# A change to a kernel

A Trainium2 kernel in Tile. Each change is traced through the code before it is run; then its result is given, and at the end why.

## The kernel

This version passes the check below. Parts that the changes do not touch are left out, as marked.

~~~python
from contextlib import ExitStack
import concourse.bass as bass
import concourse.tile as tile
from concourse import mybir
from concourse._compat import with_exitstack
F32 = mybir.dt.float32
F32R = mybir.dt.float32r
BF = mybir.dt.bfloat16
F8 = mybir.dt.float8e4
I32 = mybir.dt.int32
AF = mybir.ActivationFunctionType
ALU = mybir.AluOpType
# ... lines 13 to 15 left out
P = 128
# ... lines 17 to 34 left out
):
    nc = tc.nc
    N, F = x.shape
    NT = (N + P - 1) // P
# ... lines 39 to 41 left out
    NS = F // P
    HALF = NT // 2
    FW = F // 2
    assert F == 512 and NT % 2 == 0 and N < NP and NT < 32
    IW = HALF * P
    NA = (HALF + 1) // 2
    WA, WB = NA * P, IW - NA * P
    CUTS = ((0, WA // 2), (WA // 2, WA), (WA, WA + WB // 2), (WA + WB // 2, IW))
    assert WA // 2 <= 512
    PIECES = (0, 48, 72, 32)
    EARLY = 10
    QUADS = [(s, min(4, HALF - s)) for s in range(0, HALF, 4)]
# ... lines 54 to 56 left out
    qp = ctx.enter_context(tc.tile_pool(name="q", bufs=2, space=PSUM))
    ident = const.tile([P, P], F32, name="ident")
# ... lines 59 to 76 left out
    eps = const.tile([P, 1], F32, name="eps")
# ... lines 78 to 83 left out
    c1w = const.tile([P, 2, 2, 4], F32, name="c1w")
# ... lines 85 to 94 left out
    rec = const.tile([P, NT, 8], F32, name="rec")
# ... lines 96 to 101 left out
    mask_at = []
# ... lines 103 to 125 left out
        mv = pool.tile([P, 4, 2], F32, name="mv")
        rs = pool.tile([P, 4, 2], F32, name="rs")
# ... lines 128 to 140 left out
        H, D = layer.H, layer.D
        ys, xs, steps = [], [], []
        def load():
            for t in range(t0, t0 + n):
                xr = xpool.tile([P, F], F32, name="xr", tag="hb") if xpool else \
                    pool.tile([P, F], F32, name="xr", bufs=xbufs)
# ... lines 147 to 151 left out
        def divide(s):
            h = ys[s]
            ins = nc.vector.tensor_tensor(h.rearrange("p (h d) -> p h d", h=H), h.rearrange("p (h d) -> p h d", h=H),
                                          rec[:, t0 + s, :H].rearrange("p (h e) -> p h e", e=1).to_broadcast([P, H, D]),
                                          op=ALU.mult)
            if pinned and t0 > 2:
                tc.keep_in_program_order(ins)
            if layer.elu:
                e = pool.tile([P, F], F32, name="e", bufs=ebufs)
                ins = nc.scalar.activation(e, h, AF.Exp)
                if pinned and layer.li == 2 and (t0, s) == (2, 0):
                    tc.keep_in_program_order(ins)
                xs.append(e)
# ... lines 165 to 180 left out
        ys, steps = finish_steps(*a)
# ... lines 182 to 184 left out
    class Layer:
# ... lines 186 to 196 left out
            self.rc = pool.tile([P, NT, H], F32, name="rc")
            self.qc = pool.tile([P, NT, H], F32, name="qc")
            self.sc = pool.tile([P, NT, H], F32, name="sc")
            self.bi = pool.tile([P, NT, H], F32, name="bi")
        def piece_columns(self, pool):
            HS = self.HS
            self.sden = pool.tile([P, NT, 88 * HS], BF, name="sden")
            nc.gpsimd.memset(self.sden, 0.0)
            self.sm = pool.tile([P, NT, 32 * HS], BF, name="sm")
# ... lines 206 to 211 left out
                pt = ps.tile([P, FC, P], F32, name="pt")
# ... lines 213 to 217 left out
        def project2(self, pool, bank, wsb, xT, t):
            H, D = self.H, self.D
# ... lines 220 to 235 left out
        def mean(self, pool, bank, wsb):
# ... lines 237 to 239 left out
            for e in range(2):
                pm = bank(e)
                for c in range(FC):
                    nc.tensor.matmul(pm[:, :FW], xm[:, c:c + 1].to_broadcast([P, P]), wsb[:, c, e, :FW],
                                     start=c == 0, stop=c == FC - 1)
                nc.scalar.mul(ms[:, e * FW:(e + 1) * FW], pm[:, :FW], 1.0 / N)
            nc.sync.dma_start(out=self.vd[NP - 1:NP, :], in_=ms[0:1, :])
# ... lines 247 to 253 stand in the diff
            def clamp():
                ins = nc.vector.tensor_scalar(rc, rc, RCLAMP, -RCLAMP, op0=ALU.min, op1=ALU.max)
                if pinned:
                    tc.keep_in_program_order(ins)
                nc.scalar.activation(rc, rc, AF.Exp, scale=ALPHA - 1.0)
            def quad(s0, n):
                t0 = half * HALF + s0
                pr = qp.tile([P, 4 * P], F32, name="pr", tag="q")
                for s in range(n):
                    nc.tensor.transpose(pr[:H, s * P:(s + 1) * P], self.rc[:, t0 + s, :], ident)
                rr = pool.tile([H, 4 * P], F32, name="rr", tag=tag, bufs=bufs)
                nc.scalar.copy(rr[:, :n * P], pr[:H, :n * P])
                nc.sync.dma_start(out=self.rd[:, t0 * P:(t0 + n) * P], in_=rr[:, :n * P])
            def scales():
                nc.scalar.activation(qc, qc, AF.Exp, scale=1.0 - ALPHA)
                nc.vector.tensor_scalar(sc.bitcast(I32), qc.bitcast(I32), 0x7F800000, None,
                                        op0=ALU.bitwise_and)
# ... lines 271 to 304 stand in the diff
            return [r_]
        def wide_rows(self, ring, u):
            r_ = ring.pop(0)
            ring.append(r_)
            r_ = r_[0].tile([P, 2, IW], F32, name=r_[1])
            if u.wide:
                nc.gpsimd.dma_start(out=r_.rearrange("p k i -> p (k i)"), in_=self.rd[u.h:u.h + 1, :].to_broadcast([P, NP]))
            else:
                for k in range(2):
# ... lines 314 to 319 stand in the diff
            i0 = half * IW
            heads = list(range(s * HS, (s + 1) * HS))
            rb, self.first_rows = self.first_rows or self.rows(rp, half, s), None
            started, self.started = self.started, {}
            po = [po_p.tile([P, 512], F32, name=f"po{c}") for c in range(4)]
            if s == 0:
                self.pd = [po_p.tile([P, 512], F32, name=f"pd{c}") for c in range(2)]
                self.seen = set()
            pd, seen = self.pd, self.seen
            def den(j0, ys):
                def go(c, j, k, e, lhsT, rhs, w_, last):
                    kk = 2 * e + (k if HS == 2 else j % 2)
# ... lines 332 to 339 left out
                if s == (j0 // 2 % NS if HS == 2 else 0):
                    for j, c, k, e in order:
                        a_, w_ = part(c, e)
                        go(c, j0 + j, k, e, self.sm[:, j0 + j, 32 * k:32 * k + 32],
                           mask_at[0](j0 + j, i0 + a_, w_), w_, False)
                o = PIECES[s] - 8 * s
                for j, c, k, e in order:
                    a_, w_ = part(c, e)
# ... lines 348 to 371 stand in the diff
                    for k in range(HS):
                        nc.tensor.matmul(po[c][k * D:(k + 1) * D, :z - a_], vj[:, j % 2, k * D:(k + 1) * D],
                                         ts[k][:, a_:z], start=j == 0, stop=j == NT - 1)
                late.append(ys)
                if j % 4 == 0 and j > 0:
                    for j_ in (j - 4, j - 2):
                        den(j_, [late.pop(0), late.pop(0)])
                if background:
                    background.pop(0)()
                if aside:
                    aside.pop(0)()
            if ending:
# ... lines 384 to 390 stand in the diff
            by_dma = HS == 1 and not final
            for c, (a_, z) in enumerate(CUTS):
                if by_dma:
                    nc.vector.transpose(ob[:, a_:z], po[c][:, :z - a_])
                elif c or HS == 2:
                    nc.scalar.copy(ob[:, a_:z], po[c][:, :z - a_])
                else:
                    nc.vector.tensor_copy(ob[:, a_:z], po[c][:, :z - a_])
            start(1)
            t0 = half * HALF
            def transposed(s0, n):
                pt = qp.tile([P, 4, P], F32, name="pt", tag="q")
                for q in range(n):
                    nc.tensor.transpose(pt[:, q, :], ob[:, (s0 + q) * P:(s0 + q + 1) * P], ident)
                if final:
                    return final(s, s0, n, pt)
                if HS == 2 and half == 1 and s == NS - 1 and n < 4:
                    hb = vp.tile([P, n, P], F32, name="hb", tag="vj")
                elif HS == 2 and half == 1 and s == NS - 1 and s0 >= 8:
                    hb = sp.tile([P, 4, P], F32, name="hb", tag="db", bufs=1)
                else:
                    hb = sp.tile([P, 4, P], F32, name="hb")
                nc.scalar.copy(hb[:, :n], pt[:, :n])
                nc.sync.dma_start(out=hd[(t0 + s0) * P:(t0 + s0 + n) * P, s * P:(s + 1) * P]
                                  .rearrange("(t p) f -> p t f", p=P), in_=hb[:, :n])
# ... lines 416 to 431 left out
            db = sp.tile([P, WA], F32, name="db", bufs=1)
# ... lines 433 to 451 left out
                def place(eng=nc.gpsimd):
                    pes = yp.tile([P, HALF, 2, 2, NS], F32, name="pes", tag="y")
                    held.append(pes)
                    for kk in range(4):
                        q0, nq = (0, NA) if kk < 2 else (NA, HALF - NA)
                        src = dd[32 * kk:32 * kk + 32, :4 * nq].rearrange("i (q m) x -> m i q x", m=4)
                        for m in range(4):
                            ins = eng.dma_start(out=pes[32 * m:32 * m + 32, q0:q0 + nq, kk % 2]
                                                .rearrange("p q o s -> p q (o s)"), in_=src[m])
                            if end and kk + m == 0:
                                tc.keep_in_program_order(ins)
# ... lines 463 to 487 left out
            def sums():
                pe = po[0][:, :2 * HALF * H].rearrange("p (q o h) -> p q o h", q=HALF, o=2) if final else \
                    qp.tile([P, HALF, 2, H], F32, name="pe", tag="q")
                held.append(pe)
                for q in range(HALF):
                    e = int(q >= NA)
                    cc = c1[:, :, 8 * e:8 * e + 8] if HS == 2 else c1w[:, :, e, :]
                    nc.tensor.matmul(pe[:, q, :, :], db[:, (q - e * NA) * P:(q - e * NA + 1) * P], cc,
                                     start=True, stop=True)
            def reciprocals():
                pv = held[0].rearrange("p t o (k s) -> p t o k s", k=HS)
                for k in range(HS):
                    ins = nc.vector.tensor_tensor(r_[:, :, k, ss], pv[:, :, 0, k, ss], rc[:, :, k, ss], op=ALU.mult)
                    if HS == 2:
# ... lines 502 to 518 stand in the diff
                    tc.tile_pool(name="at_s", bufs=2, reuse_waits="tile") as sp, \
                    tc.tile_pool(name="at_po", bufs=1, space=PSUM, reuse_waits="tile") as po_p:
                pools = (tp, yp, vp, rp, sp, po_p)
                jobs = []
                aside = list(aside)
                self.started = {}
                units = [(half, s) for half in range(2) for s in range(NS)] + [None]
                for n, (half, s) in enumerate(units[:-1]):
                    if extra:
# ... lines 528 to 535 stand in the diff
                    f()
    class Unit:
        def __init__(self, group, pos, of, half=None, head=None):
            self.group, self.pos, self.of = group, pos, of
            self.wide, self.half, self.h = half is None, half, head
            self.slot = head // 2
            self.parity = head % 2
            self.first, self.last = pos == 0, pos == of - 1
# ... lines 544 to 552 left out
    def unit8(self, pools, n, ring, background, aside, ending=None):
        tp, yp, vp, sp, po_p = pools
        u = UNITS[n]
        D = self.D
        rb, self.first_rows = self.first_rows or self.wide_rows(ring, u), None
        po = [po_p.tile([P, 512], F32, name=f"po{c}") for c in range(4)]
# ... lines 559 to 564 left out
        pd, seen = self.pd, self.seen
        f0 = u.h * D
        FV = D if u.wide else 2 * D
# ... lines 568 to 586 left out
        def weights(j, t, y, k):
            if u.wide:
                h, to, yo, ro, m = u.h, *(a.rearrange("p k i -> p (k i)") for a in (t, y, rb)), mask_at[0](j, 0, NP)
            else:
                h, to, yo, ro, m = u.h + k, t[:, k, :], y[:, k, :], rb[:, k, :], mask_at[0](j, u.base(k), IW)
            nc.vector.scalar_tensor_tensor(to, ro, self.qc[:, j, h:h + 1], m, op0=ALU.max, op1=ALU.mult)
            nc.scalar.activation(yo, to, AF.Sigmoid, bias=self.bi[:, j, h:h + 1],
                                 scale=self.sc[:, j, h:h + 1], saturate=False)
        made = {}
        late = []
        for j in range(NT):
            if j % 2 == 0:
                vj = vp.tile([P, 2, FV], F32, name="vj")
# ... lines 600 to 623 left out
        ob = sp.tile([P, IW], F32, name="ob", bufs=1)
        for c, (a_, z) in enumerate(CUTS):
            nc.scalar.copy(ob[:, a_:z], po[c][:, :z - a_])
        def transposed(s0, n_):
            pt = qp.tile([P, 4, P], F32, name="pt", tag="q")
            for q in range(n_):
                nc.tensor.transpose(pt[:, q, :], ob[:, (s0 + q) * P:(s0 + q + 1) * P], ident)
            if end and n_ < 4:
                hb = vp.tile([P, n_, P], F32, name="hb", tag="vj")
            elif end and s0 >= 8:
                hb = sp.tile([P, 4, P], F32, name="hb", tag="db", bufs=1)
            else:
                hb = sp.tile([P, 4, P], F32, name="hb")
            nc.scalar.copy(hb[:, :n_], pt[:, :n_])
            for k in range(2 if u.wide else 1):
                w_ = D if u.wide else 2 * D
                r0 = u.base(k) + s0 * P
                nc.sync.dma_start(out=hd[r0:r0 + n_ * P, f0:f0 + w_].rearrange("(t p) f -> p t f", p=P),
                                  in_=hb[:, :n_, k * w_:(k + 1) * w_])
        nothing = lambda: None
        jobs = [nothing, nothing]
        for s0, n_ in QUADS:
# ... lines 646 to 648 left out
        slots = slice(1, NS) if u.wide else slice(0, 1)
# ... lines 650 to 652 left out
        db = sp.tile([P, WA], F32, name="db", bufs=1)
# ... lines 654 to 659 left out
            def sums():
                pe = qp.tile([P, HALF, 2, 2 * NS], F32, name="pe", tag="q")
                held.append(pe)
                for q in range(HALF):
                    e = int(q >= NA)
                    nb = WB // 2 // P
                    x_ = q * P if not e else (q - NA) // nb * (WA // 2) + (q - NA) % nb * P
                    nc.tensor.matmul(pe[:, q, :, :], db[:, x_:x_ + P], c1[:, :, 8 * e:8 * e + 8], start=True, stop=True)
# ... lines 668 to 702 left out
        held = []
        def place(pool):
            pes = pool.tile([P, HALF, 2, 2, NS], F32, name="pes", tag="pes", bufs=1)
            held.append(pes)
            for kk in range(4):
                q0, nq = (0, NA) if kk < 2 else (NA, HALF - NA)
                src = dd[32 * kk:32 * kk + 32, :4 * nq].rearrange("i (q m) x -> m i q x", m=4)
                for m in range(4):
                    ins = nc.sync.dma_start(out=pes[32 * m:32 * m + 32, q0:q0 + nq, kk % 2]
                                            .rearrange("p q o s -> p q (o s)"), in_=src[m])
                    if kk + m == 0:
                        tc.keep_in_program_order(ins)
# ... lines 715 to 727 left out
        self.late = [place, lambda pool: finish_sums()]
        return jobs
    def attention8(self, ring, extra, aside, ending):
        with tc.tile_pool(name="at_t", bufs=3, reuse_waits="tile") as tp, \
                tc.tile_pool(name="at_y", bufs=3, reuse_waits="tile") as yp, \
                tc.tile_pool(name="at_v", bufs=3, reuse_waits="tile") as vp, \
                tc.tile_pool(name="at_s", bufs=2, reuse_waits="tile") as sp, \
                tc.tile_pool(name="at_po", bufs=1, space=PSUM, reuse_waits="tile") as po_p:
# ... lines 736 to 747 left out
        i0 = q * QW
# ... lines 749 to 755 left out
        i0 = q * QW
# ... lines 757 to 761 left out
    def mask_steps(pool, pieces, lag, on_act, pinned, ahead=0):
        held = []
        def step(k):
            if k < len(pieces):
                held.append(mask_load(pool, *pieces[k], nc.scalar if k < ahead else nc.sync))
            if k >= lag:
                ins = mask_set(held[k - lag], *pieces[k - lag], on_act=(k - lag) in on_act)
                if pinned:
                    tc.keep_in_program_order(ins)
                held[k - lag] = None
        return [lambda k=k: step(k) for k in range(len(pieces) + lag)]
    def count_jobs(pool, half):
        jobs = []
        for s0, n in QUADS:
# ... lines 776 to 784 left out
            def none(i0=i0, w_=w_, held=held):
                ct = pool.tile([P, 4 * P], BF, name="ct", tag="hb")
                nc.scalar.copy(ct[:, :w_], held["p"][:, :w_])
                pn = qp.tile([P, 4 * P], F32, name="pn", tag="q")
                nc.tensor.matmul(pn[:, :w_], below, ct[:, :w_], start=True, stop=True)
                nc.vector.tensor_scalar(ct[:, :w_], pn[:, :w_], 128.0, None, op0=ALU.min)
                nc.sync.dma_start(out=ctd[:, i0:i0 + w_], in_=ct[:NT + 1, :w_])
                nb = pool.tile([P, 4 * P], F8, name="nb", tag="hb")
                nc.vector.tensor_scalar(nb[:, :w_], ct[:, :w_], 0.0, None, op0=ALU.is_equal, saturate=False)
                nc.sync.dma_start(out=mask0[P - 1:P, NT - 1, i0:i0 + w_], in_=nb[NT:NT + 1, :w_])
# ... lines 795 to 801 stand in the diff
        def start(self):
            self.early = self.pools.enter_context(tc.tile_pool(name="mk_a", bufs=1, side="right", reuse_waits="tile"))
            self.tiles = {j: self.early.tile([P, NP], F8, name=f"mk{j}") for j in range(self.FIRST)}
        def rest(self):
            pool = self.pools.enter_context(tc.tile_pool(name="mk_b", bufs=1, reuse_waits="tile"))
            for j in range(self.FIRST, NT):
                self.tiles[j] = pool.tile([P, NP], F8, name=f"mk{j}")
        def load(self, j, half, eng=nc.sync):
            hs = slice(half * IW, (half + 1) * IW)
            ins = eng.dma_start(out=self.tiles[j][:, hs], in_=md[j * P:(j + 1) * P, hs])
# ... lines 812 to 815 left out
    mask_tiles = MaskTiles()
    def sage(first, first_pool, xin, prev, nxt, wsrc, dst, ring):
# ... lines 818 to 821 left out
        RING, AHEAD, FIRST = 16, 8, 8
        with tc.tile_pool(name="sg_z", bufs=1, reuse_waits="tile") as zp, \
                tc.tile_pool(name="sg_k", bufs=1, reuse_waits="tile") as kpa, \
                tc.tile_pool(name="sg_m", bufs=2, reuse_waits="tile") as mbp, \
                tc.tile_pool(name="sg_c", bufs=3, reuse_waits="tile") as cyp:
# ... lines 827 to 874 left out
            with tc.tile_pool(name="sa_w", bufs=1, reuse_waits="tile") as wp, \
                    tc.tile_pool(name="sa", bufs=2, reuse_waits="tile") as fp, \
                    tc.tile_pool(name="sa_t", bufs=2, reuse_waits="tile") as sp, \
# ... lines 878 to 883 left out
                    pt = ps.tile([P, FC, P], F32, name="pt")
# ... lines 885 to 915 left out
                        pt = ps.tile([P, FC, P], F32, name="pt")
# ... lines 917 to 945 left out
            with tc.tile_pool(name="sb_w", bufs=1, reuse_waits="tile") as wp, \
                    tc.tile_pool(name="sb_k", bufs=1, reuse_waits="tile") as kpb, \
                    tc.tile_pool(name="sb", bufs=1, reuse_waits="tile") as sp, \
                    tc.tile_pool(name="sb_ps", bufs=1, space=PSUM, reuse_waits="tile") as ps, \
                    tc.tile_pool(name="sb_pk", bufs=1, space=PSUM, reuse_waits="tile") as pkp:
# ... lines 951 to 978 left out
                for b in range(len(blocks)):
                    t0, i0 = blocks[b]
                    for s in range(G):
# ... lines 982 to 993 left out
                        if t0 + s == 0:
                            tc.keep_in_program_order(nc.vector.tensor_copy(
                                wsb[:, :, :, FW:], wa[nxt.li].rearrange("p c (e h) -> p c e h", e=2)))
                        y = output(acc, t0 + s)
                        held = {}
                        def job1(y=y, t=t0 + s, held=held):
                            held["xT"] = nxt.project1(sp, ps, y, t, t < NT - 2)
                        def job2(t=t0 + s, held=held):
# ... lines 1002 to 1007 stand in the diff
                            mask_tiles.load(j, 0, nc.gpsimd)
                        nxt.first_rows = nxt.wide_rows(ring, UNITS[0])
                while jobs:
                    jobs.pop(0)()
                nxt.mean(sp, bank, wsb)
    def third(first):
        with tc.tile_pool(name="col3", bufs=1) as cp:
            rp = mask_tiles.early.tile([P, 2, IW], F32, name="rba")
            L3.columns(cp)
            L3.more_columns(cp)
            sums = ExitStack()
            L3.piece_columns(sums.enter_context(tc.tile_pool(name="more3", bufs=1, side="right")))
            with tc.tile_pool(name="p_w", bufs=1, reuse_waits="tile") as wp, \
                    tc.tile_pool(name="p", bufs=3, reuse_waits="tile") as pp, \
                    tc.tile_pool(name="p_f", bufs=2, reuse_waits="tile") as fp, \
                    tc.tile_pool(name="p_ps", bufs=2, space=PSUM, reuse_waits="tile") as ps:
# ... lines 1024 to 1038 left out
                for t0 in range(0, NT, 2):
                    ys = ahead
# ... lines 1041 to 1043 left out
                    for s, y in enumerate(ys):
                        t = t0 + s
                        store_tile(x3, y, t, nc.sync)
                        xT = L3.project1(pp, ps, y, t)
                        if s == 0 and groups:
                            ahead, steps = groups.pop(0)
                            for f in steps:
                                f()
                        if pend:
                            L3.project2(pp, bank, wsb, *pend)
                        pend = (xT, t)
# ... lines 1055 to 1061 stand in the diff
                L3.project2(pp, bank, wsb, *pend)
                L3.mean(pp, bank, wsb)
            with tc.tile_pool(name="f3", bufs=2) as fp, tc.tile_pool(name="f4", bufs=1) as gp:
                g = gp.tile([P, HALF, F], F32, name="g")
                st = gp.tile([P, HALF, 2, 6], F32, name="st4")
                mv = gp.tile([P, HALF, 2], F32, name="mv4")
                rs = gp.tile([P, HALF, 2], F32, name="rs4")
                FB = F - P
# ... lines 1070 to 1072 left out
                def later(s):
                    jobs = []
                    if s == 0:
                        jobs += [none] * 12
                        for t0 in range(0, HALF, 2):
                            ys, steps = finish_steps(fp, x3, L3, t0, min(2, HALF - t0), 2, together=True)
# ... lines 1079 to 1094 left out
                def first_slots(q0, n):
                    y = g[:, q0:q0 + n, :2 * P]
                    xe = []
                    def divide():
                        xr = fp.tile([P, 2, 2 * P], F32, name="xr")
                        nc.gpsimd.dma_start(out=xr[:, :n], in_=x3[(HALF + q0) * P:(HALF + q0 + n) * P, :2 * P]
                                            .rearrange("(q p) f -> p q f", p=P))
                        for q in range(q0, q0 + n):
                            yq = g[:, q, :2 * P].rearrange("p (h d) -> p h d", d=P)
                            nc.vector.tensor_tensor(yq, yq, rec[:, HALF + q, :2].rearrange("p (h e) -> p h e", e=1)
                                                    .to_broadcast([P, 2, P]), op=ALU.mult)
                        e = fp.tile([P, 2, 2 * P], F32, name="e")
                        nc.scalar.activation(e[:, :n], y, AF.Exp)
                        xe.extend((xr, e))
                    def add():
                        xr, e = xe
                        nc.vector.scalar_tensor_tensor(xr[:, :n], e[:, :n], 1.0, xr[:, :n], op0=ALU.min, op1=ALU.add)
                        nc.vector.scalar_tensor_tensor(y, y, 0.0, xr[:, :n], op0=ALU.max, op1=ALU.add)
                    return [divide, add]
                def final(s, q0, n, pt):
                    qs = slice(q0, q0 + n)
                    if s < 2:
# ... lines 1117 to 1171 stand in the diff
        layer.sm1 = a.rearrange("p c x -> p (c x)")[:, :4 * HALF].rearrange("p (t o k) -> p t o k", o=2, k=2)
    fin0 = ExitStack()
    f0 = fin0.enter_context(tc.tile_pool(name="fin0", bufs=1, side="right"))
    with tc.tile_pool(name="mask0", bufs=1, reuse_waits="tile") as mp0, \
            tc.tile_pool(name="col0", bufs=1) as cp, \
            tc.tile_pool(name="at_r0", bufs=1, reuse_waits="tile") as rp:
        ring = [(rp, "rba")]
        mask0 = mp0.tile([P, NT, NP], F8, name="mask")
# ... lines 1180 to 1183 left out
        with tc.tile_pool(name="p_w", bufs=1, reuse_waits="tile") as wp, \
                tc.tile_pool(name="p", bufs=3, reuse_waits="tile") as pp, \
                tc.tile_pool(name="p_r", bufs=8, reuse_waits="tile") as rw0, \
                tc.tile_pool(name="p_ps", bufs=2, space=PSUM, reuse_waits="tile") as ps:
# ... lines 1188 to 1221 left out
            for t in range(1, NT):
# ... lines 1223 to 1228 left out
                if t == HALF + 1:
                    L0.prepare(pp, 0)
                    L0.cut(pp, 0)
                if t == NT - 6:
                    L0.first_rows = L0.wide_rows(ring, UNITS[0])
            L0.project2(pp, bank, wsb, *pend)
            for f in msteps:
                f()
# ... lines 1237 to 1244 stand in the diff
                jobs = []
                for li, wT, a in ((2, w2T, a2), (3, w3T, a3)):
                    held = {}
                    jobs += [lambda k=k, li=li, wT=wT, a=a, held=held:
                             attend(f0, "h", wa[li], wT, a, k, held) for k in range(FC)]
                return jobs
            if n == 3:
                return [lambda t=t: tc.keep_in_program_order(
# ... lines 1253 to 1255 left out
        rest = ExitStack()
        rawp = rest.enter_context(tc.tile_pool(name="raw", bufs=2))
        ring.insert(0, (rest.enter_context(tc.tile_pool(name="at_s0", bufs=1, reuse_waits="tile")), "rbb"))
# ... lines 1259 to 1263 left out
        attention8(L0, ring, first_jobs, [lambda n=n: some(n) for n in range(len(msteps) * 3 // 4 + 1)],
                     ending=lambda sp: ends.extend(finish(f0, x, L0, 0, 2, 2, nc.sync, None, sp)))
        rest.close()
    with tc.tile_pool(name="col2", bufs=1) as cp:
# ... lines 1268 to 1271 left out
        with tc.tile_pool(name="fin2", bufs=1, side="right") as f2:
            ends = []
            mask_at[0] = mask_tiles.at
            mask_tiles.rest()
            with tc.tile_pool(name="at_r2", bufs=1, reuse_waits="tile") as rp, \
                    tc.tile_pool(name="more2", bufs=1, reuse_waits="tile") as mp:
                ring.insert(0, (rp, "rbb"))
# ... lines 1279 to 1286 stand in the diff
                        mask_tiles.load(j + mask_tiles.FIRST, 0)
                    mask_tiles.load(j, 1)
                attention8(L2, ring, second_jobs, [lambda j=j: reload(j) for j in range(NT)],
                           ending=lambda sp: ends.extend(finish(f2, x2, L2, 0, 2, 2, nc.sync, None, sp, 1)))
            third(ends)
        mask_tiles.pools.close()
def _layout(inputs):
# ... lines 1294 to 1318 left out
    arrays, args = {}, []
# ... lines 1320 to 1329 left out
~~~

## The check

Each version is built for the chip and then run in the instruction-level simulator with its race detector on. The run must end, and the outputs must be finite and agree with the reference within bounds. A version can fail by a data race, a semaphore race, a deadlock, NaN or inf, wrong values, a read of memory that it has not written, or a refusal by the build. The simulator fills memory that was never written with NaN and refuses most reads of bytes that still belong to an earlier tile. Tile gives a tile its slot at its first write; tiles of one tag take their slots in the order in which the code first writes them, while other ready work may be reordered; a deadlock over slots is found when the kernel is built.

## Change 1, to the kernel above

~~~diff
--- before.py
+++ after.py
@@ -247,7 +247,7 @@
         def prepare(self, *args, **kwargs):
             for f in self.prepare_steps(*args, **kwargs):
                 f()
-        def prepare_steps(self, pool, half, tag="rr", bufs=2, pinned=False):
+        def prepare_steps(self, pool, half, tag="rr", bufs=2, pinned=False, early=False):
             H = self.H
             ts = slice(half * HALF, (half + 1) * HALF)
             rc, qc, sc, bi = (a[:, ts, :] for a in (self.rc, self.qc, self.sc, self.bi))
@@ -271,34 +271,52 @@
                 nc.vector.reciprocal(sc, sc)
                 nc.vector.tensor_scalar(sc, sc, STEP, None, op0=ALU.mult)
                 nc.vector.scalar_tensor_tensor(bi, qc, -1.0, sc, op0=ALU.mult, op1=ALU.mult)
-            return [clamp] + [lambda s0=s0, n=n: quad(s0, n) for s0, n in QUADS] + [scales]
-        def cut(self, pool, half, tag="pc", bufs=1, pinned=False):
-            H = self.H
+            quads = [lambda s0=s0, n=n: quad(s0, n) for s0, n in QUADS]
+            if early:
+                return [lambda: [clamp(), scales()]] + quads
+            return [clamp] + quads + [scales]
+        def cut(self, *args, **kwargs):
+            for f in self.cut_steps(*args, **kwargs):
+                f()
+        def cut_steps(self, pool, half, tag="pc", bufs=1, pinned=False, casts=None):
+            H, HS = self.H, self.HS
             ts = slice(half * HALF, (half + 1) * HALF)
             qc, dc = self.qc[:, ts, :], self.dc[:, ts, :]
-            pc = pool.tile([P, HALF, H, 8], BF, name="pc", tag=tag, bufs=bufs)
-            nc.gpsimd.memset(pc, 0.0)
-            rest = pool.tile([P, HALF, H], F32, name="rest", bufs=1)
-            for c0 in (0, 3):
+            held = []
+            cast = nc.scalar.copy if casts else nc.vector.tensor_copy
+            def chain(c0):
+                if not c0:
+                    pc = pool.tile([P, HALF, H, 8], BF, name="pc", tag=tag, bufs=bufs)
+                    nc.gpsimd.memset(pc, 0.0)
+                    held.extend((pc, pool.tile([P, HALF, H], F32, name="rest", bufs=1)))
+                pc, rest = held
                 if c0:
                     nc.vector.tensor_tensor(dc, dc, qc, op=ALU.mult)
-                ins = nc.vector.tensor_copy(pc[:, :, :, c0], dc)
-                if pinned:
+                ins = cast(pc[:, :, :, c0], dc)
+                if pinned and not casts:
                     tc.keep_in_program_order(ins)
-                nc.vector.tensor_tensor(rest, dc, pc[:, :, :, c0], op=ALU.subtract)
-                nc.vector.tensor_copy(pc[:, :, :, c0 + 1], rest)
+                ins = nc.vector.tensor_tensor(rest, dc, pc[:, :, :, c0], op=ALU.subtract)
+                if pinned and casts:
+                    tc.keep_in_program_order(ins)
+                cast(pc[:, :, :, c0 + 1], rest)
                 nc.vector.tensor_tensor(rest, rest, pc[:, :, :, c0 + 1], op=ALU.subtract)
-                nc.vector.tensor_copy(pc[:, :, :, c0 + 2], rest)
-            HS = self.HS
-            sv = self.sden.rearrange("p t (k x) -> p t k x", k=HS)
-            for s_ in range(NS):
-                o = PIECES[s_]
-                nc.vector.tensor_copy(sv[:, ts, :, o:o + 6], pc[:, :, s_ * HS:(s_ + 1) * HS, :6])
-            for k in range(HS):
-                m = self.sm[:, ts, 32 * k:32 * k + 32].rearrange("p t (s c) -> p t s c", c=8)
-                for c0, f in ((0, -0.5), (3, -1.0)):
-                    nc.vector.tensor_scalar(m[:, :, :, c0:c0 + 3], pc[:, :, k::HS, c0:c0 + 3], f, None,
-                                            op0=ALU.mult)
+                cast(pc[:, :, :, c0 + 2], rest)
+            def place():
+                pc = held[0]
+                sv = self.sden.rearrange("p t (k x) -> p t k x", k=HS)
+                for s_ in range(NS):
+                    o = PIECES[s_]
+                    (nc.vector.tensor_copy if casts is None else nc.scalar.copy)(
+                        sv[:, ts, :, o:o + 6], pc[:, :, s_ * HS:(s_ + 1) * HS, :6])
+                for k in range(HS):
+                    m = self.sm[:, ts, 32 * k:32 * k + 32].rearrange("p t (s c) -> p t s c", c=8)
+                    for c0, f in ((0, -0.5), (3, -1.0)):
+                        if casts is None:
+                            nc.vector.tensor_scalar(m[:, :, :, c0:c0 + 3], pc[:, :, k::HS, c0:c0 + 3], f, None,
+                                                    op0=ALU.mult)
+                        else:
+                            nc.scalar.mul(m[:, :, :, c0:c0 + 3], pc[:, :, k::HS, c0:c0 + 3], f)
+            return [lambda: chain(0), lambda: chain(3), place]
         def rows(self, rp, half, s):
             r_ = rp[:, s % 2, :]
             nc.gpsimd.dma_start(out=r_, in_=self.rd[s:s + 1, half * IW:(half + 1) * IW].to_broadcast([P, IW]))
@@ -314,6 +332,16 @@
                     nc.gpsimd.dma_start(out=r_[:, k, :], in_=self.rd[2 * u.slot + k:2 * u.slot + k + 1,
                                                                      u.half * IW:(u.half + 1) * IW].to_broadcast([P, IW]))
             return r_
+        def weights(self, tp, yp, j, h, rb, i0, lo=0, w=IW, pinned=False):
+            t = tp.tile([P, IW], F32, name="t")
+            ins = nc.vector.scalar_tensor_tensor(t[:, :w], rb[:, lo:lo + w], self.qc[:, j, h:h + 1],
+                                                 mask_at[0](j, i0 + lo, w), op0=ALU.max, op1=ALU.mult)
+            if pinned:
+                tc.keep_in_program_order(ins)
+            y = yp.tile([P, IW], F8, name="y")
+            nc.scalar.activation(y[:, :w], t[:, :w], AF.Sigmoid, bias=self.bi[:, j, h:h + 1],
+                                 scale=self.sc[:, j, h:h + 1], saturate=False)
+            return t, y
         def unit(self, pools, half, s, background, aside, final=None, ending=None, following=None):
             H, D, HS = self.H, self.D, self.HS
             tp, yp, vp, rp, sp, po_p = pools
@@ -348,24 +376,14 @@
                     go(c, j0 + j, k, e, self.sden[:, j0 + j, 88 * k + o:88 * k + o + 32],
                        ys[j][k][:, a_:a_ + w_], w_,
                        s == NS - 1 or final is not None and s > 0)
-            def weights(j, k, rb=rb, h0=heads[0], i0=i0, pinned=False):
-                h = h0 + k
-                t = tp.tile([P, IW], F32, name="t")
-                ins = nc.vector.scalar_tensor_tensor(t, rb[k], self.qc[:, j, h:h + 1],
-                                                     mask_at[0](j, i0, IW), op0=ALU.max, op1=ALU.mult)
-                if pinned:
-                    tc.keep_in_program_order(ins)
-                y = yp.tile([P, IW], F8, name="y")
-                nc.scalar.activation(y, t, AF.Sigmoid, bias=self.bi[:, j, h:h + 1],
-                                     scale=self.sc[:, j, h:h + 1], saturate=False)
-                return t, y
             late = []
             for j in range(NT):
                 if j % 2 == 0:
                     vj = vp.tile([P, 2, P], F32, name="vj")
                     nc.sync.dma_start(out=vj, in_=self.vd[j * P:(j + 2) * P, s * P:(s + 1) * P]
                                       .rearrange("(t p) f -> p t f", p=P))
-                ts, ys = zip(*([started.pop(j)] if j in started else [weights(j, k) for k in range(HS)]))
+                ts, ys = zip(*([started.pop(j)] if j in started else
+                               [self.weights(tp, yp, j, heads[k], rb[k], i0) for k in range(HS)]))
                 if following and j == HALF:
                     self.first_rows = self.rows(rp, *following)
                 for c, (a_, z) in enumerate(CUTS):
@@ -384,7 +402,8 @@
                 ending(sp)
             def start(j):
                 if following:
-                    self.started[j] = weights(j, 0, self.first_rows, following[1], following[0] * IW, True)
+                    self.started[j] = self.weights(tp, yp, j, following[1], self.first_rows[0], following[0] * IW, 0,
+                                                   WA if following == (1, NS - 1) else IW, True)
             start(0)
             den(NT - 2, late)
             ob = sp.tile([P, IW], F32, name="ob", bufs=1)
@@ -502,17 +521,96 @@
                         tc.keep_in_program_order(ins)
                     nc.vector.tensor_tensor(r_[:, :, k, ss], pv[:, :, 1, k, ss], r_[:, :, k, ss], op=ALU.add)
                 nc.vector.reciprocal(rec[:, t0:t0 + HALF, hs], rec[:, t0:t0 + HALF, hs])
-            if not final:
-                return jobs[:2] + [sums, nothing, reciprocals] + jobs[2:]
-            take = []
-            def step(k):
-                if k < len(QUADS):
-                    take.append(transposed(*QUADS[k]))
-            jobs = [lambda: step(0), lambda: step(1), sums, reciprocals]
-            for k in range(len(QUADS)):
-                jobs += [lambda k=k: take[k](), lambda k=k: step(k + 2)]
+            return jobs[:2] + [sums, nothing, reciprocals] + jobs[2:]
+        def last_unit(self, pools, background, aside, slots):
+            tp, yp, vp, rp, sp, po_p = pools
+            s = NS - 1
+            rb = self.first_rows[0]
+            started, self.started = self.started, {}
+            po = [po_p.tile([P, 512], F32, name=f"po{c}") for c in range(4)]
+            pd, seen = self.pd, self.seen
+            ob = sp.tile([P, IW], F32, name="ob", bufs=1)
+            o = PIECES[s] - 8 * s
+            db = None
+            for e, (lo, w) in enumerate(((0, WA), (WA, WB))):
+                wc, nq = w // 2, w // P
+                def den(j0, ys):
+                    for c in range(2):
+                        for j in (0, 1):
+                            kk = 2 * e + j
+                            assert (kk, c) in seen
+                            nc.tensor.matmul(pd[c][32 * kk:32 * kk + 32, :wc], self.sden[:, j0 + j, o:o + 32],
+                                             ys[j][:, c * wc:(c + 1) * wc], start=False, skip_group_check=True,
+                                             stop=j0 == NT - 2)
+                late = []
+                for j in range(NT):
+                    if j % 2 == 0:
+                        vj = vp.tile([P, 2, P], F32, name="vj")
+                        nc.sync.dma_start(out=vj, in_=self.vd[j * P:(j + 2) * P, s * P:(s + 1) * P]
+                                          .rearrange("(t p) f -> p t f", p=P))
+                    t, y = started.pop(j) if not e and j in started else self.weights(tp, yp, j, s, rb, IW, lo, w)
+                    for c in range(2):
+                        nc.tensor.matmul(po[2 * e + c][:, :wc], vj[:, j % 2, :], t[:, c * wc:(c + 1) * wc],
+                                         start=j == 0, stop=j == NT - 1)
+                    late.append(y)
+                    if j % 4 == 0 and j > 0:
+                        for j_ in (j - 4, j - 2):
+                            den(j_, [late.pop(0), late.pop(0)])
+                    if background:
+                        background.pop(0)()
+                    if aside:
+                        aside.pop(0)()
+                den(NT - 2, late)
+                if db is None:
+                    db = sp.tile([P, WA], F32, name="db", bufs=1)
+                    nc.gpsimd.memset(db[64:, :], 0.0)
+                for c in range(2):
+                    (nc.scalar.copy if c or not e else nc.vector.tensor_copy)(
+                        ob[:, lo + c * wc:lo + (c + 1) * wc], po[2 * e + c][:, :wc])
+                for c in range(2):
+                    (nc.scalar.copy if c else nc.vector.tensor_copy)(
+                        db[64 * e:64 * e + 64, c * wc:(c + 1) * wc], pd[c][64 * e:64 * e + 64, :wc])
+                jobs = self.last_jobs(e, ob, db, po[2 * e], slots)
+                if e == 0:
+                    while background:
+                        background.pop(0)()
+                    while aside:
+                        aside.pop(0)()
+                    background.extend(jobs)
             return jobs
-        def attention(self, rp, extra=None, aside=(), later=None, final=None, ending=None):
+        def last_jobs(self, e, ob, db, pe, slots):
+            s = NS - 1
+            nq = (WB if e else WA) // P
+            r_, rc = (a[:, HALF + e * NA:HALF + e * NA + nq, s] for a in (rec, self.rc))
+            pe = pe[:, :2 * nq * NS].rearrange("p (q o h) -> p q o h", q=nq, o=2)
+            quads = [(q, min(4, e * NA + nq - q)) for q in range(e * NA, e * NA + nq, 4)]
+            takes = []
+            def transposed(k):
+                if k >= len(quads):
+                    return
+                q0, n = quads[k]
+                pt = qp.tile([P, 4, P], F32, name="pt", tag="q")
+                for q in range(n):
+                    nc.tensor.transpose(pt[:, q, :], ob[:, (q0 + q) * P:(q0 + q + 1) * P], ident)
+                takes.append(slots(q0, n, pt, e))
+            def sums():
+                for q in range(nq):
+                    nc.tensor.matmul(pe[:, q, :, :], db[:, q * P:(q + 1) * P], c1w[:, :, e, :], start=True, stop=True)
+            def reciprocals():
+                nc.vector.tensor_tensor(r_, pe[:, :, 0, s], rc, op=ALU.mult)
+                nc.vector.tensor_tensor(r_, pe[:, :, 1, s], r_, op=ALU.add)
+                nc.vector.reciprocal(r_, r_)
+            ks = range(len(quads))
+            if e:
+                jobs = [lambda: transposed(0), lambda: transposed(1), sums, reciprocals]
+                for k in ks:
+                    jobs += [lambda k=k: takes[k][0](), lambda k=k: transposed(k + 2)]
+                return jobs
+            return [lambda: None, lambda: transposed(0), lambda: [sums(), transposed(1)], lambda: None, reciprocals,
+                    lambda: [f() for t in takes for f in t[:2]]] + \
+                [lambda k=k, i=i: takes[k][i]() for k in ks for i in (2, 3)] + \
+                [lambda k=k: [f() for f in takes[k][4:]] for k in ks] + slots(0, nq, None, 2)
+        def attention(self, rp, extra=None, aside=(), later=None, final=None, slots=None):
             with tc.tile_pool(name="at_t", bufs=3 * self.HS, reuse_waits="tile") as tp, \
                     tc.tile_pool(name="at_y", bufs=7, reuse_waits="tile") as yp, \
                     tc.tile_pool(name="at_v", bufs=3, reuse_waits="tile") as vp, \
@@ -528,8 +626,10 @@
                         jobs += extra(sp, half, s)
                     if later and half == 1:
                         aside += later(s)
-                    jobs += self.unit(pools, half, s, jobs, aside, final if half else None,
-                                      ending if (half, s) == (1, NS - 1) else None, units[n + 1])
+                    if (half, s) == (1, NS - 1):
+                        jobs += self.last_unit(pools, jobs, aside, slots)
+                        break
+                    jobs += self.unit(pools, half, s, jobs, aside, final if half else None, None, units[n + 1])
                 while jobs:
                     jobs.pop(0)()
                 for f in aside:
@@ -795,7 +895,7 @@
             jobs += [lambda f=counts: f(0, NT), none]
         return jobs
     class MaskTiles:
-        FIRST = 3
+        FIRST = 2
         def __init__(self):
             self.pools = ExitStack()
             self.tiles = {}
@@ -1002,6 +1102,8 @@
                             nxt.project2(sp, bank, wsb, held["xT"], t)
                             if t == HALF - 1:
                                 side.extend(nxt.prepare_steps(sp, 0, "xT", 1))
+                                nxt.first_cut = nxt.cut_steps(mask_tiles.early, 0, "pc", 1, False, False)
+                                side.extend((nxt.first_cut.pop(0), nxt.first_cut.pop(0)))
                         jobs += [job1, job2]
                     if b == len(blocks) - 2:
                         for j in range(mask_tiles.FIRST):
@@ -1055,7 +1157,7 @@
                         if t == HALF + 1:
                             L3.prepare(pp, 0)
                             L3.first_rows = L3.rows(rp, 0, 0)
-                            L3.cut(pp, 0)
+                            L3.cut(pp, 0, "pc", 1, False, True)
                     if t0 == 0:
                         L3.project2(pp, bank, wsb, *pend)
                         pend = None
@@ -1117,55 +1219,67 @@
                         nc.vector.tensor_copy(g[:, qs, s * P:(s + 1) * P], pt[:, :n])
                         return
                     y = g[:, qs, s * P:(s + 1) * P]
-                    held = {}
-                    def divide():
-                        held["h"] = fp.tile([P, 4, P], F32, name="h", bufs=2) if q0 < 8 or s < NS - 1 else \
-                            fp.tile([P, n, P], F32, name=f"h{q0}", bufs=1)
-                        return nc.vector.tensor_tensor(held["h"][:, :n], pt[:, :n], rec[:, HALF + q0:HALF + q0 + n, s:s + 1]
-                                                       .to_broadcast([P, n, P]), op=ALU.mult)
-                    def exp():
-                        held["e"] = fp.tile([P, 4, P], F32, name="e") if q0 < 8 or s < NS - 1 else \
-                            fp.tile([P, n, P], F32, name=f"e{q0}", bufs=1)
-                        return nc.scalar.activation(held["e"][:, :n], held["h"][:, :n], AF.Exp)
-                    def add1():
-                        return nc.vector.scalar_tensor_tensor(y, held["e"][:, :n], 1.0, y, op0=ALU.min, op1=ALU.add)
-                    def add2():
-                        return nc.vector.scalar_tensor_tensor(y, held["h"][:, :n], 0.0, y, op0=ALU.max, op1=ALU.add)
-                    if s == NS - 1:
-                        lasts.append((q0, n, exp, add1, add2))
-                        return lambda: keep(divide())
-                    divide()
-                    exp()
-                    add1()
-                    add2()
-                lasts = []
-                keep = tc.keep_in_program_order
-                L3.attention(rp, lambda pool, half, s: [lambda: L3.prepare(fp, 1, "xr", 2), lambda: L3.cut(fp, 1, "e", 2)]
-                             if (half, s) == (0, 0) else [], later=later, final=final)
-                def scale(q0, n):
-                    qs = slice(q0, q0 + n)
-                    keep(nc.vector.reciprocal(rs[:, qs, 0], rs[:, qs, 0]))
-                    keep(nc.vector.scalar_tensor_tensor(rs[:, qs, 1], mv[:, qs, 0], -1.0, rs[:, qs, 0],
-                                                        op0=ALU.mult, op1=ALU.mult))
-                    for q in range(q0, q0 + n):
+                    h = fp.tile([P, 4, P], F32, name="h", bufs=2)
+                    nc.vector.tensor_tensor(h[:, :n], pt[:, :n], rec[:, HALF + q0:HALF + q0 + n, s:s + 1]
+                                            .to_broadcast([P, n, P]), op=ALU.mult)
+                    e = fp.tile([P, 4, P], F32, name="e")
+                    nc.scalar.activation(e[:, :n], h[:, :n], AF.Exp)
+                    nc.vector.scalar_tensor_tensor(y, e[:, :n], 1.0, y, op0=ALU.min, op1=ALU.add)
+                    nc.vector.scalar_tensor_tensor(y, h[:, :n], 0.0, y, op0=ALU.max, op1=ALU.add)
+                def scale(q0, n, keep, split):
+                    def factors():
+                        qs = slice(q0, q0 + n)
+                        keep(nc.vector.reciprocal(rs[:, qs, 0], rs[:, qs, 0]))
+                        keep(nc.vector.scalar_tensor_tensor(rs[:, qs, 1], mv[:, qs, 0], -1.0, rs[:, qs, 0],
+                                                            op0=ALU.mult, op1=ALU.mult))
+                    def one(q):
                         y = g[:, q, :]
-                        if q % 2 == 1:
+                        if q % 2 == split:
                             keep(nc.scalar.activation(y, y, AF.Identity, bias=rs[:, q, 1:2], scale=rs[:, q, 0:1]))
                         else:
                             keep(nc.vector.tensor_scalar(y, y, rs[:, q, 0:1], rs[:, q, 1:2], op0=ALU.mult, op1=ALU.add))
                         store(y, HALF + q, q)
-                for _, _, exp, _, _ in lasts:
-                    keep(exp())
-                for k, (q0, n, _, add1, add2) in enumerate(lasts):
-                    keep(add1())
-                    keep(add2())
-                    for q in range(q0, q0 + n):
+                    return [factors] + [lambda q=q: one(q) for q in range(q0, q0 + n)]
+                def slots(q0, n, pt, e):
+                    keep = tc.keep_in_program_order if e == 1 else lambda ins: ins
+                    qs = slice(q0, q0 + n)
+                    if e == 2:
+                        return [lambda: nc.scalar.activation(rs[:, qs, 0], mv[:, qs, 1], AF.Sqrt, bias=eps)] + \
+                            scale(q0, n, keep, 1)
+                    y = g[:, qs, (NS - 1) * P:]
+                    h = fp.tile([P, 4, P], F32, name="h", bufs=2)
+                    ex = fp.tile([P, 4, P], F32, name="e")
+                    def divide():
+                        keep(nc.vector.tensor_tensor(h[:, :n], pt[:, :n], rec[:, HALF + q0:HALF + q0 + n, NS - 1:NS]
+                                                     .to_broadcast([P, n, P]), op=ALU.mult))
+                    def exp():
+                        keep(nc.scalar.activation(ex[:, :n], h[:, :n], AF.Exp))
+                    def add1():
+                        keep(nc.vector.scalar_tensor_tensor(y, ex[:, :n], 1.0, y, op0=ALU.min, op1=ALU.add))
+                    def add2():
+                        keep(nc.vector.scalar_tensor_tensor(y, h[:, :n], 0.0, y, op0=ALU.max, op1=ALU.add))
+                    def stats(q):
                         keep(nc.vector.bn_stats(out=st[:, q, 1, :], in_=g[:, q, FB:]))
                         keep(nc.vector.bn_aggr(out=mv[:, q, :], in_=st[:, q, :, :]))
+                    parts = [divide, exp, add1, add2] + [lambda q=q: stats(q) for q in range(q0, q0 + n)]
+                    if e == 1:
+                        lasts.append((q0, n, parts))
+                    return parts
+                lasts = []
+                L3.attention(rp, lambda pool, half, s: [lambda: L3.prepare(fp, 1, "xr", 2), lambda: L3.cut(fp, 1, "e", 2)]
+                             if (half, s) == (0, 0) else [], later=later, final=final, slots=slots)
+                keep = tc.keep_in_program_order
+                for _, _, parts in lasts:
+                    parts[1]()
+                for k, (q0, n, parts) in enumerate(lasts):
+                    for f in parts[2:]:
+                        f()
                     keep(nc.scalar.activation(rs[:, q0:q0 + n, 0], mv[:, q0:q0 + n, 1], AF.Sqrt, bias=eps))
                     if k > 0:
-                        scale(*lasts[k - 1][:2])
-                scale(*lasts[-1][:2])
+                        for f in scale(*lasts[k - 1][:2], keep, 1):
+                            f()
+                for f in scale(*lasts[-1][:2], keep, 1):
+                    f()
                 sums.close()
     L0, L2, L3 = Layer(0, 8, False), Layer(2, 8, True), Layer(3, 4, True)
     for layer, a in ((L0, xsum), (L2, wa[2])):
@@ -1237,8 +1351,8 @@
             L0.mean(pp, bank, wsb)
         def first_jobs(pool, n):
             if n == 0:
-                return [lambda: None] * 2 + [lambda: L0.prepare(f0, 1, "h", 2, True), lambda: L0.cut(f0, 1, "h", 2, True)] + \
-                    count_jobs(pool, 0)
+                parts, cuts = L0.prepare_steps(f0, 1, "h", 2, True, True), L0.cut_steps(f0, 1, "h", 2, True, True)
+                return [lambda: None] * 2 + parts + cuts + count_jobs(pool, 0)
             if n == 1:
                 return count_jobs(pool, 1)
             if n == 2:
@@ -1279,8 +1393,8 @@
                 L2.piece_columns(mp)
                 def second_jobs(pool, n):
                     if n == 0:
-                        return [lambda: L2.cut(mp, 0, "pc", 1, True)] + [lambda: None] * 2 + \
-                            [lambda: L2.prepare(mp, 1, "rr", 1, True), lambda: L2.cut(mp, 1, "pc", 1, True)]
+                        parts, cuts = L2.prepare_steps(mp, 1, "rr", 1, True, True), L2.cut_steps(mask_tiles.early, 1, "pc", 1, True, True)
+                        return [L2.first_cut.pop()] + [lambda: None] * 2 + parts + cuts
                     return []
                 def reload(j):
                     if j + mask_tiles.FIRST < NT:
~~~

### Trace

1. The hunks, in order.
 - `prepare_steps` gains `early`, which joins clamp and scales ahead of the quads.
 - `cut` becomes `cut_steps`: `chain(0)`, `chain(3)`, `place`, with `casts` moving work to ScalarE. It touches `pc`, `rest`, `dc`, `sden` and `sm`.
 - `weights` becomes a method with a window `lo`, `w`; `unit` and `start` use it.
 - `last_unit` and `last_jobs` replace unit (1, 3) of layer 3. They touch `po0..3`, `pd`, `ob`, `db`, tag `q` and `rec`.
 - `attention` calls `last_unit` and breaks.
 - `MaskTiles.FIRST` goes from 3 to 2.
 - In sage, the first two cut steps of layer 2 go to `side`.
 - L3's first cut uses `casts=True`.
 - `final`, `scale` and `slots` are rewritten in `third`.
 - `first_jobs` and `second_jobs` use step lists.

2. Sizes. `NT` is not printed. The den loop pops fours at j = 4, 8, ... and ends with `den(NT - 2, late)`, so NT ≡ 2 mod 4. `s0 >= 8` makes HALF exceed 8, and `WA // 2 <= 512` with NT < 32 bounds it. NT = 22 is used for the hand run: HALF 11, NA 6, WA 768, WB 640, IW 1408. QUADS is (0,4), (4,4), (8,3).

3. `early`. Can a quad read `rc` before its exp? `[lambda: [clamp(), scales()]] + quads` issues clamp first. `scales` touches `qc`, `sc`, `bi` and the quads touch `rc`, so the swap is harmless. The positional call `prepare_steps(f0, 1, "h", 2, True, True)` binds pinned and early.

4. Do the split steps arrive in time? Weights at j ≥ 11 read half-1 `qc`, `sc`, `bi`. With one job per trip, layer 0 runs scales at job 2 and `place` at job 8. Layer 2 runs scales at 3 and `place` at 9. The half-1 rows of `sden` are first needed by den(10). In the printed `unit` loop that is issued at j = 12, whose block runs den(8) and den(10) before that trip's pop; job 9 has run by then. The pop rate in `unit8` is left out.

5. `cut_steps` state. `held` is filled by `chain(0)`; `chain(3)` and `place` unpack it. With `casts=False`, `cast` is VectorE and `place` takes the ScalarE branch, since False is not None. `nc.scalar.copy` and `nc.scalar.mul` read and write SBUF with [P,11,HS,6] and [P,11,4,3] patterns, both legal. Factors -0.5 and -1.0 are exact in bf16. Each subtraction reads the piece actually written, so a change of casting engine leaves the decomposition self-consistent.

6. Layer 2's split over two phases. `first_cut.pop(0)` twice leaves `place`, and `first_cut.pop()` in `second_jobs` takes it. The chain's `dc*qc` needs scales, which stands before it in `side`. Could half 1's `pc` (tag "pc", bufs 1, same pool) overwrite half 0's? Half 0's `place` is job 0 and half 1's memset is job 7, so Tile makes the memset wait for readers issued earlier. `sden` comes from `L2.piece_columns(mp)` just above. Whether `side` is emptied depends on left-out lines; it grew from 5 to 7 steps, with eleven t's left after t = 10.

7. Space. One mask tile is NP = 2816 bytes. `mk_a` loses 2816 and gains 1408 (`pc`) + 352 (`rest`): −1056. `mk_b` gains 2816. `more2` loses 1760. The layer-2 sum is 0. In `third` the net is +1760, against the removed `h8` and `e8` (1536 each, 3072) in the attention part. In the projection part the total cannot be formed.

8. `FIRST = 2`. `reload(j)` loads tile j+2, so tile 2 is loaded at trip 0 and tile 21 at trip 19. Reads at trip j, or of a pair j, j+1 from even j, have their loads issued earlier. `rest()` allocates from the same constant, so every tile is covered.

9. The handover to `last_unit`. `start(0)` and `start(1)` run in unit (1,2) with `following == (1, 3)` and width WA. In the last unit e = 0 pops them, and its matmuls read `t[:, c*384:(c+1)*384]`, all written. For e = 1, `started.pop(j)` is not used and weights use lo = 768, w = 640, reading 0..640 of fresh tiles. `self.first_rows[0]` is the [P, IW] row list entry that `rows` returned.

10. `den` in `last_unit`. Is the stationary window right? For s = 3, o = 32 − 24 = 8, so columns 8..40 place piece 32..37 at rows 24..29, clear of pieces at 0, 48 and 72. `start=False` adds on the bits that unit s = 0 set. kk = 0,1 are touched only for e = 0 and kk = 2,3 for e = 1. At j = 4, five tiles are in `late` and four leave; at j = 20 den(16) and den(18) run; the end leaves 20 and 21. y needs at most about six of 7 buffers.

11. PSUM sharing. While e = 1 adds to rows 64..127 of `pd`, the copies read rows 0..63 of the same bank. The PSUM page of the Trainium skill says different quadrants do not collide, and Tile orders same-bank accesses within a tensor anyway. `pe` for e = 0 lies in `po[0]`, whose data was copied to `ob`, and e = 1 uses `po[2]` and `po[3]`. Its 48 columns fit; every sum matmul has start and stop, so cleared bits harm nothing.

12. Is `db` read unwritten? For e = 0 the contraction covers 128 partitions. `nc.gpsimd.memset(db[64:, :], 0.0)` writes rows 64..127 and the two copies write rows 0..63 over 768 columns. For e = 1 rows 64..127 get 0..640 and rows 0..63 keep finite values, which the e-th plane of `c1w` must ignore, as the former full `db` required. The e = 1 copies follow the e = 0 sums in code, since those jobs sit in `background`.

13. Do the e = 0 jobs finish? Quads (0,4), (4,2): 6 + 4 + 2 + 8 = 20 jobs in 22 trips. `takes` is filled at jobs 1 and 2 before job 5 uses it. The two `pt` hold both `q` buffers until the divides; e = 1's transposes come later. `h` and `e` with two buffers serve (0,4), (4,2), then (6,4), (10,1); the first pair's add2 is issued before the second pair's divide, so no slot cycle.

14. `reciprocals`: one PSUM operand each, shapes [P, nq] from `pe[:, :, 0, s]`, `rec`, `rc`. They precede every divide. Stats need `st[:, q, 0]` from `later`; `while aside` drains those before e = 0's jobs enter. Final loops use `lasts[k - 1][:2]`, which is (q0, n), and `scale` returns callables that are called.

15. The removed `take` path. Could units (1,1) or (1,2) reach the new common return? Before, `take[k]()` would have called None for s < 3, so such units leave earlier, in unprinted lines.

16. Nothing printed fails. The riskiest access is the e = 0 sum over all 128 rows of `db`, closed by the `memset` of `db[64:, :]`. Remaining doubt lies in the unprinted `unit8` pop rate, the draining of `side` and space in the projection part of `third`. The forecast is a pass.

Verdict before the run: it passes the check (chance of passing: 77 in 100).

### Result

The version passed the check.

## Why change 1 passed

A near version produced NaN or inf:

~~~text
NonfiniteError: rec_100 has 65536 nonfinite elements, 100%
~~~

From that version to this one (the hunks that bear on the fault; one other is left out):

~~~diff
--- before.py
+++ after.py
@@ -571,26 +571,5 @@
                     (nc.scalar.copy if c else nc.vector.tensor_copy)(
                         db[64 * e:64 * e + 64, c * wc:(c + 1) * wc], pd[c][64 * e:64 * e + 64, :wc])
-                r_, rc = (a[:, HALF + e * NA:HALF + e * NA + nq, s] for a in (rec, self.rc))
-                pe = po[2 * e][:, :2 * nq * NS].rearrange("p (q o h) -> p q o h", q=nq, o=2)
-                quads = [(q, min(4, e * NA + nq - q)) for q in range(e * NA, e * NA + nq, 4)]
-                def transposed(k):
-                    if k >= len(quads):
-                        return
-                    q0, n = quads[k]
-                    pt = qp.tile([P, 4, P], F32, name="pt", tag="q")
-                    for q in range(n):
-                        nc.tensor.transpose(pt[:, q, :], ob[:, (q0 + q) * P:(q0 + q + 1) * P], ident)
-                    takes.append(slots(q0, n, pt, e))
-                def sums():
-                    for q in range(nq):
-                        nc.tensor.matmul(pe[:, q, :, :], db[:, q * P:(q + 1) * P], c1w[:, :, e, :], start=True, stop=True)
-                def reciprocals():
-                    nc.vector.tensor_tensor(r_, pe[:, :, 0, s], rc, op=ALU.mult)
-                    nc.vector.tensor_tensor(r_, pe[:, :, 1, s], r_, op=ALU.add)
-                    nc.vector.reciprocal(r_, r_)
-                takes = []
-                jobs = [lambda: transposed(0), lambda: transposed(1), sums, reciprocals]
-                for k in range(len(quads)):
-                    jobs += [lambda k=k: takes[k][0](), lambda k=k: transposed(k + 2)]
+                jobs = self.last_jobs(e, ob, db, po[2 * e], slots)
                 if e == 0:
                     while background:
@@ -598,10 +577,38 @@
                     while aside:
                         aside.pop(0)()
-                    jobs = [lambda: None, lambda: transposed(0), lambda: [sums(), transposed(1)], lambda: None, reciprocals,
-                            lambda: [f() for t in takes for f in t[:2]]] + \
-                        [lambda k=k, i=i: takes[k][i]() for k in range(len(quads)) for i in (2, 3)]
-                    background.extend(jobs + [lambda k=k: [f() for f in takes[k][4:]] for k in range(len(quads))])
-                    background.extend(slots(0, nq, None, 2))
+                    background.extend(jobs)
             return jobs
+        def last_jobs(self, e, ob, db, pe, slots):
+            s = NS - 1
+            nq = (WB if e else WA) // P
+            r_, rc = (a[:, HALF + e * NA:HALF + e * NA + nq, s] for a in (rec, self.rc))
+            pe = pe[:, :2 * nq * NS].rearrange("p (q o h) -> p q o h", q=nq, o=2)
+            quads = [(q, min(4, e * NA + nq - q)) for q in range(e * NA, e * NA + nq, 4)]
+            takes = []
+            def transposed(k):
+                if k >= len(quads):
+                    return
+                q0, n = quads[k]
+                pt = qp.tile([P, 4, P], F32, name="pt", tag="q")
+                for q in range(n):
+                    nc.tensor.transpose(pt[:, q, :], ob[:, (q0 + q) * P:(q0 + q + 1) * P], ident)
+                takes.append(slots(q0, n, pt, e))
+            def sums():
+                for q in range(nq):
+                    nc.tensor.matmul(pe[:, q, :, :], db[:, q * P:(q + 1) * P], c1w[:, :, e, :], start=True, stop=True)
+            def reciprocals():
+                nc.vector.tensor_tensor(r_, pe[:, :, 0, s], rc, op=ALU.mult)
+                nc.vector.tensor_tensor(r_, pe[:, :, 1, s], r_, op=ALU.add)
+                nc.vector.reciprocal(r_, r_)
+            ks = range(len(quads))
+            if e:
+                jobs = [lambda: transposed(0), lambda: transposed(1), sums, reciprocals]
+                for k in ks:
+                    jobs += [lambda k=k: takes[k][0](), lambda k=k: transposed(k + 2)]
+                return jobs
+            return [lambda: None, lambda: transposed(0), lambda: [sums(), transposed(1)], lambda: None, reciprocals,
+                    lambda: [f() for t in takes for f in t[:2]]] + \
+                [lambda k=k, i=i: takes[k][i]() for k in ks for i in (2, 3)] + \
+                [lambda k=k: [f() for f in takes[k][4:]] for k in ks] + slots(0, nq, None, 2)
         def attention(self, rp, extra=None, aside=(), later=None, final=None, slots=None):
             with tc.tile_pool(name="at_t", bufs=3 * self.HS, reuse_waits="tile") as tp, \
~~~

The version holds because `jobs = self.last_jobs(e, ob, db, po[2 * e], slots)` gives each half its own scope. The half-0 jobs are queued by `background.extend(jobs)` and called during the half-1 `j` loop.

In the near version `transposed`, `sums` and `reciprocals` were defined inside the `for e, (lo, w)` loop of `last_unit`. Python closures look names up when called, and the loop's second trip had by then set `e` to 1 and `nq` to `WB // P`. With the trace's assumed 11 tiles per half, that is 5 instead of 6. `quads`, `takes`, `pe` and `r_` were still those of half 0, since they are rebound only after the `j` loop.

So half 0's `sums` used `c1w[:, :, e, :]` with plane 1 over a `db` whose rows 64 to 127 hold the zeros of `memset(db[64:, :], 0.0)`. Likely, since the contents of `c1w` are left out, the sums were zero, and `nc.vector.reciprocal(r_, r_)` gave inf. The closure also passed `e` as 1 to `slots`, so half-0 quads joined `lasts`.

The message's 65536 elements equal 128 × 4 × 128, the operand `rec[...].to_broadcast([P, n, P])` that `divide` reads for a quad of four tiles. The rule is Python's late binding, read from the code.

On a chip. No chip run of this version is shown, and a pass in the simulator leaves that open.

The trace in hindsight. The forecast was right. Steps 12 to 14 carried the verdict for `last_unit`: rows of `db` written, 20 jobs for 22 trips, the jobs from `later` drained before the stats. Step 13 settled that `takes` is filled before use, but did not ask which `e` and `nq` the queued closures would read; that is the fault the near version had, and `last_jobs` answers it.

Steps resting on left-out lines or a guess, among others: 2 (22 tiles assumed), 4 (the `unit8` pop rate), 6 (draining of `side`), 7 (space in the projection part), 12 (the planes of `c1w`) and 15 (where earlier units return). The pass settles the doubts about `side`, the pop rate and space for this simulator run.

To carry over. When jobs built in a loop are queued and called during the loop's next trip, check every loop variable their closures read; a helper called per trip, or default arguments, fixes the values.
